# Decoder layer with self-attention, cross-attention and a top-two mixture of experts

A Trainium2 kernel in raw Bass, and a series of changes to it. Each change is traced through the code, then its result is given.

The kernel runs self-attention with 8 heads, masked cross-attention with 16 heads and a gated feed-forward over 8 experts, each stage over 16 groups of 512 tokens. Activations and weights are split into fp16 high and low halves, and `three` forms each product from three matmuls that accumulate in PSUM. Within an attention group, units flow from `scores` and `top` through `less_max`, `ex`, `flip`, `values` and `norm`, with alternating banks and buffers chosen by `u % 2`. The tensor engine multiplies and transposes, the scalar engine takes exponentials and high halves, the vector engine takes low halves, maxima and norms, and the Pool engine stages copies. Counting semaphores, one set per attention layer in `sems` and others outside it, order the hand-overs between the engines.

## The inputs

The reference program's inputs, by name, type and shape:

~~~text
x: float32 [128, 64, 128]
ctx_1024: float32 [128, 64, 128]
mask_BxSxS2_bf0: bool [128, 64, 64]
L0_attn_Wq: float32 [128, 128]
L0_attn_bq: float32 [128]
L0_attn_Wk: float32 [128, 128]
L0_attn_bk: float32 [128]
L0_attn_Wv: float32 [128, 128]
L0_attn_bv: float32 [128]
L0_attn_Wo: float32 [128, 128]
L0_attn_bo: float32 [128]
L0_xattn_Wq: float32 [128, 128]
L0_xattn_Wk: float32 [128, 128]
L0_xattn_Wv: float32 [128, 128]
L0_xattn_Wo: float32 [128, 128]
L0_ffn_W1: float32 [8, 512, 128]
L0_ffn_W2: float32 [8, 128, 512]
L0_ffn_Wr: float32 [8, 128]
~~~

## The kernel

This version passes the check below.

~~~python
import numpy as np
import concourse.bass as bass
from concourse import mybir
from contextlib import ExitStack
F32, F16, BF16, U8, U32 = (mybir.dt.float32, mybir.dt.float16, mybir.dt.bfloat16, mybir.dt.uint8, mybir.dt.uint32)
ACT = mybir.ActivationFunctionType
ALU = mybir.AluOpType
AX = mybir.AxisListType
B, S, D = 128, 64, 128
TOK = B * S
P = 128
NT = TOK // P
GT = 4
GTOK = GT * P
G = NT // GT
GB = GTOK // S
HB = GB // 2
E, DFF, FC = 8, 512, 4
EPS = 1e-5
WS = 64.0
IWS = 1.0 / WS
BIG = float(2.0 ** 100)
class Layer:
    def __init__(self, name, heads, cross, w):
        self.name, self.cross = name, cross
        self.dk = D // heads
        self.quads = heads // 4
        self.nh = self.quads * 2
        self.wq, self.wk, self.wv, self.wo = w
        self.qclasses = 4 if cross else 2
        self.masks = 8 if cross else 0
        self.qscale = IWS * float(np.float32(self.dk ** -0.5))
    def classes(self, quad):
        return 2 * (quad // 2), 2 * (quad % 2)
SELF = Layer("self", 8, False, (0, 1, 2, 3))
CROSS = Layer("cross", 16, True, (4, 5, 6, 7))
def wait(eng, sem, value):
    if isinstance(value, int) and value <= 0:
        return
    eng.wait_ge(sem, value)
def wait_apart(eng, sem, value, reached, count):
    value = value if isinstance(value, int) else eng.to_reg(value)
    eng.wait_ge(reached, count)
    wait(eng, sem, value)
def units(layer):
    return [(u // 2, u % 2) for u in range(layer.nh)]
def program(nc, x, ctx_in, mask, wstack, biases, w1, w2, wr, const, out):
    ctx = ExitStack()
    with ctx:
        def sb(name, shape, dt):
            return ctx.enter_context(nc.sbuf_tensor(name, shape, dt))
        def sem(name):
            return ctx.enter_context(nc.semaphore(name))
        X = sb("X", [P, NT, D], F32)
        ident = sb("ident", [P, P], F32)
        cst = sb("cst", [P, 24], F32)
        Wf = sb("Wf", [P, 8, D], F32)
        Wh = sb("Wh", [P, 8, D], F16)
        Wl = sb("Wl", [P, 8, D], F16)
        Wrf = sb("Wrf", [P, E], F32)
        Wrh = sb("Wrh", [P, E], F16)
        Wrl = sb("Wrl", [P, E], F16)
        bf = sb("bf", [2, 4 * D], F32)
        bh = sb("bh", [2, 4 * D], F16)
        bl = sb("bl", [2, 4 * D], F32)
        b2 = sb("b2", [P, 4 * D], F16)
        ones2 = sb("ones2", [P, GTOK], F16)
        bigI = sb("bigI", [P, P], BF16)
        negI = sb("negI", [P, P], BF16)
        W1h = sb("W1h", [P, E * DFF], F16)
        W1l = sb("W1l", [P, E * DFF], F16)
        W2h = sb("W2h", [P, E * DFF], F16)
        W2l = sb("W2l", [P, E * DFF], F16)
        wst = sb("wst", [P, E * DFF], F32)
        xth = [sb(f"xth{i}", [P, GTOK], F16) for i in range(2)]
        xtl = [sb(f"xtl{i}", [P, GTOK], F16) for i in range(2)]
        cin = [sb(f"cin{i}", [P, GT, D], F32) for i in range(2)]
        cth = [sb(f"cth{i}", [P, GTOK], F16) for i in range(2)]
        ctl = [sb(f"ctl{i}", [P, GTOK], F16) for i in range(2)]
        mraw = [sb(f"mraw{i}", [P, GB, S], U8) for i in range(2)]
        mbf = [sb(f"mbf{i}", [P, GB, S], BF16) for i in range(2)]
        qh = sb("qh", [P, GTOK], F16)
        ql = sb("ql", [P, GTOK], F16)
        qzh = [sb(f"qzh{i}", [P, GB, 4, S], F16) for i in range(2)]
        qzl = [sb(f"qzl{i}", [P, GB, 4, S], F16) for i in range(2)]
        kh = sb("kh", [P, GTOK], F16)
        kl = sb("kl", [P, GTOK], F16)
        vz = {}
        for la in (SELF, CROSS):
            for part in "hl":
                vz[la.name, part] = [sb(f"vz_{la.name}_{part}{i}", [P, 2, GT * la.quads, 2, 2, la.dk + 1], F16)
                                     for i in range(2)]
        pr = [sb(f"pr{i}", [P, 512], F32) for i in range(2)]
        pth = [sb(f"pth{i}", [P, 512], F16) for i in range(2)]
        ptl = [sb(f"ptl{i}", [P, 512], F16) for i in range(2)]
        mx = [sb(f"mx{i}", [P, 8], BF16) for i in range(2)]
        rc = [sb(f"rc{i}", [P, HB, 4], F32) for i in range(2)]
        at = [sb(f"at{i}", [P, GT, D], F32) for i in range(2)]
        ath = sb("ath", [P, GTOK], F16)
        atl = sb("atl", [P, GTOK], F16)
        xs = [sb(f"xs{i}", [P, GT, D], F32) for i in range(2)]
        z = sb("z", [P, GT, D], F32)
        z2 = sb("z2", [P, GT, D], F32)
        st = sb("st", [P, GT, 6], F32)
        mv = sb("mv", [P, GT, 2], F32)
        ve = sb("ve", [P, GT], F32)
        mhalf = sb("mhalf", [P, GT], F32)
        rstd = sb("rstd", [P, GT], F32)
        XTh = sb("XTh", [P, TOK], F16)
        XTl = sb("XTl", [P, TOK], F16)
        lg, prob, hot0, hot1 = (wst[:, n * NT * E:(n + 1) * NT * E].rearrange("p (t e) -> p t e", e=E) for n in range(4))
        hot = (hot0, hot1)
        rt = wst[:, 4 * NT * E:4 * NT * E + 7 * NT].rearrange("p (r t) -> p r t", t=NT)
        gate = sb("gate", [P, G, E, GT], F32)
        kzh, kzl = ([XTh[:, n * 4 * GTOK:(n + 1) * 4 * GTOK].rearrange("p (b c s) -> p b c s", b=GB, c=4) for n in (m, m + 1)]
                    for m in (0, 2))
        s32 = pr + [xs[i][:].rearrange("p t d -> p (t d)") for i in range(2)]
        sh = pth + xth
        sl = ptl + xtl
        bank = [ctx.enter_context(nc.psum_tensor(f"bank{i}", [P, 512], F32)) for i in range(8)]
        SC, TB, PVB, M0, M1 = bank[0:2], bank[2:4], bank[4:6], bank[6], bank[7]
        ld_x = [sem("ld_x0"), sem("ld_x1")]
        ld_w, ld_w1, ld_w2 = sem("ld_w"), sem("ld_w1"), sem("ld_w2")
        pool_ready, prep, wh_done, w1_split, w2_split = (sem(n) for n in "pool_ready prep wh_done w1_split w2_split".split())
        var_eps = sem("var_eps")
        ld_c = [sem("ld_c0"), sem("ld_c1")]
        ld_m = [sem("ld_m0"), sem("ld_m1")]
        mask_done = sem("mask_done")
        NAMES = ("xs xt xh xl ct ch cl q qh ql k kh klo kl kz v vh vl s mx inj ex t ph pl pv rc nm at ah al o zz st mv rs fin").split()
        sems = {la.name: {n: sem(f"{la.name}_{n}") for n in NAMES} for la in (SELF, CROSS)}
        r_xt, r_xh, r_xl, r_lg, r_lc = sem("r_xt"), sem("r_xh"), sem("r_xl"), sem("r_lg"), sem("r_lc")
        r_xs, r_sub, r_ex = sem("r_xs"), sem("r_sub"), sem("r_ex")
        f_h, f_si, f_sl, f_y, f_ac, f_st, f_mv, f_rs, f_fin, stored = (sem(n) for n in (
            "f_h f_si f_sl f_y f_ac f_st f_mv f_rs f_fin stored").split())
        block = ctx.enter_context(nc.Block())
        x_v = x.rearrange("b s d -> (b s) d").rearrange("(g t p) d -> g p t d", t=GT, p=P)
        c_v = ctx_in.rearrange("b s d -> (b s) d").rearrange("(g t p) d -> g p t d", t=GT, p=P)
        o_v = out.rearrange("b s d -> (b s) d").rearrange("(g t p) d -> g p t d", t=GT, p=P)
        m_v = mask.rearrange("(g b) q k -> g q b k", b=GB)
        def over_groups(eng, body):
            body(0, 0, True, False)
            with eng.Fori(0, (G - 2) // 2) as j:
                body(2 * j + 1, 1, False, False)
                body(2 * j + 2, 0, False, False)
            body(G - 1, 1, False, True)
        def expert_loop(eng, expert):
            def rest(g):
                with eng.Fori(1, E // 2) as j:
                    expert(g, 2 * j, 0, False, False)
                    expert(g, 2 * j + 1, 1, False, False)
            expert(0, 0, 0, True, True)
            expert(0, 1, 1, False, False)
            rest(0)
            with eng.Fori(1, G) as g:
                expert(g, 0, 0, False, True)
                expert(g, 1, 1, False, False)
                rest(g)
        def vsrc(la, b2_, jp):
            return M0[S * b2_:S * b2_ + S, :].rearrange("p (n j c d) -> p n j c d", j=2, c=2, d=la.dk)[:, :, jp]
        def vdst(la, part, i, b2_, jp):
            return vz[la.name, part][i][S * jp:S * jp + S, b2_, :, jp, :, 0:la.dk]
        @block.sync
        def _(sp):
            sp.dma_start(ident[:], const[:, 0:P]).then_inc(ld_w, 16)
            sp.dma_start(cst[:], const[:, P:P + 24]).then_inc(ld_w, 16)
            sp.dma_start(Wf[:], wstack.rearrange("w p d -> p w d")).then_inc(ld_w, 16)
            sp.dma_start(Wrf[:], wr).then_inc(ld_w, 16)
            sp.dma_start(bf[0:1, :], biases).then_inc(ld_w, 16)
            sp.dma_start(bf[1:2, :], biases).then_inc(ld_w, 16)
            for g in range(2):
                sp.dma_start(X[:, g * GT:(g + 1) * GT, :], x_v[g]).then_inc(ld_x[g], 16)
            with sp.Fori(1, G // 2) as j:
                for i in range(2):
                    wait_apart(sp, ld_x[i], 16 * j, ld_x[i], 16)
                    sp.dma_start(X[:, bass.ds((2 * j + i) * GT, GT), :], x_v[bass.ds(2 * j + i, 1)].rearrange("o p t d -> p (o t) d")).then_inc(ld_x[i], 16)
            sp.dma_start(wst[:], w1).then_inc(ld_w1, 16)
            for g in range(2):
                sp.dma_start(cin[g][:], c_v[g]).then_inc(ld_c[g], 16)
                for c in range(2):
                    sp.dma_start(mraw[g][S * c:S * c + S], m_v[g]).then_inc(ld_m[g], 16)
            sp.wait_ge(w1_split, 2)
            sp.dma_start(wst[:], w2).then_inc(ld_w2, 16)
            sc = sems["cross"]
            with sp.Fori(1, G // 2) as j:
                for i in range(2):
                    wait_apart(sp, sc["ct"], 2 * j + i - 1, ld_x[i], 16)
                    sp.dma_start(cin[i][:], c_v[bass.ds(2 * j + i, 1)].rearrange("o p t d -> p (o t) d")).then_inc(ld_c[i], 16)
                    wait_apart(sp, mask_done, 2 * j + i - 1, ld_x[i], 16)
                    for c in range(2):
                        sp.dma_start(mraw[i][S * c:S * c + S], m_v[bass.ds(2 * j + i, 1)].rearrange("o q b k -> q (o b) k")).then_inc(ld_m[i], 16)
            with sp.Fori(0, G) as g:
                wait_apart(sp, f_fin, g + 1, ld_x[0], 16)
                sp.dma_start(o_v[bass.ds(g, 1)].rearrange("o p t d -> p (o t) d"), z[:]).then_inc(stored, 16)
            sp.wait_ge(stored, 16 * G)
        @block.gpsimd
        def _(pool):
            nc.gpsimd.memset(ones2[:], 1.0).then_inc(pool_ready, 1)
            nc.gpsimd.memset(mhalf[:], -0.5).then_inc(pool_ready, 1)
            nc.gpsimd.memset(b2[:], 0.0).then_inc(pool_ready, 1)
            zeroed = [nc.gpsimd.memset(v[:].rearrange("p a b c d e -> p (a b c d e)"), 0.0).then_inc(pool_ready, 1)
                      for pair in vz.values() for v in pair]
            pool.wait_ge(pool_ready, 3 + len(zeroed))
            for la in (SELF, CROSS):
                for v in vz[la.name, "h"]:
                    for jp in range(2):
                        for par in range(2):
                            nc.gpsimd.memset(v[S * jp:S * jp + S, par, :, jp, :, la.dk:la.dk + 1], WS).then_inc(pool_ready, 1)
            def stage(g, i, done, transposed):
                wait_apart(pool, transposed, g - 1, pool_ready, POOL_READY)
                nc.gpsimd.tensor_copy(xs[i][:], X[:, bass.ds(g * GT, GT), :]).then_inc(done, 1)
            def inv_std(g, stats_done, before, done):
                wait_apart(pool, stats_done, g + 1, pool_ready, POOL_READY)
                nc.gpsimd.tensor_scalar(ve[:], mv[:, :, 1], EPS, None, ALU.add).then_inc(var_eps, 1)
                pool.wait_ge(var_eps, before + g + 1)
                nc.gpsimd.tensor_tensor(rstd[:], ve[:], mhalf[:], ALU.pow).then_inc(done, 1)
            def convert(g, i):
                wait_apart(pool, ld_m[i], 16 * (g - i) + 32, pool_ready, POOL_READY)
                if not isinstance(g, int) or g >= 2:
                    wait_apart(pool, sems["cross"]["s"], (g - 1) * CROSS.nh, pool_ready, POOL_READY)
                nc.gpsimd.tensor_copy(mbf[i][:], mraw[i][:]).then_inc(mask_done, 1)
            def attention(la, before):
                s = sems[la.name]
                def ahead(g, i):
                    if not la.cross:
                        wait_apart(pool, ld_x[i], 8 * (g - i) + 16, pool_ready, POOL_READY)
                    stage(g, i, s["xs"], s["xt"])
                    if la.cross:
                        convert(g, i)
                def body(g, i, first, last):
                    if not last:
                        ahead(g + 1, 1 - i)
                    if not first:
                        inv_std(g - 1, s["mv"], before, s["rs"])
                ahead(0, 0)
                over_groups(pool, body)
                inv_std(G - 1, s["mv"], before, s["rs"])
            pool.wait_ge(pool_ready, POOL_READY)
            attention(SELF, 0)
            pool.wait_ge(sems["self"]["fin"], G)
            attention(CROSS, G)
            pool.wait_ge(sems["cross"]["fin"], G)
            for g in range(2):
                nc.gpsimd.tensor_copy(xs[g][:], X[:, g * GT:(g + 1) * GT, :]).then_inc(r_xs, 1)
            with pool.Fori(1, G // 2) as j:
                for i in range(2):
                    wait_apart(pool, r_xt, 2 * j + i - 1, pool_ready, POOL_READY)
                    nc.gpsimd.tensor_copy(xs[i][:], X[:, bass.ds((2 * j + i) * GT, GT), :]).then_inc(r_xs, 1)
            with pool.Fori(0, G) as g:
                inv_std(g, f_mv, 2 * G, f_rs)
        @block.tensor
        def _(pe):
            def three(out_, l, r, start=True, stop=True, last_inc=None, **kw):
                (lh, ll), (rh, rl) = l, r
                nc.tensor.matmul(out_, lh, rh, start=start, stop=False, **kw)
                nc.tensor.matmul(out_, lh, rl, start=False, stop=False, **kw)
                return nc.tensor.matmul(out_, ll, rh, start=False, stop=stop, **kw)
            def attention(la):
                s = sems[la.name]
                us = units(la)
                W = 4 * (la.dk + 1)
                def XT(g, i):
                    pe.wait_ge(s["xs"], g + 1)
                    wait(pe, s["vl"], g)
                    for t in range(GT):
                        m = nc.tensor.transpose(M0[:, t * P:(t + 1) * P], xs[i][:, t, :], ident[:])
                    m.then_inc(s["xt"], 1)
                def CT(g, i):
                    pe.wait_ge(ld_c[i], 8 * (g - i) + 16)
                    wait(pe, s["zz"], g - 2)
                    for t in range(GT):
                        m = nc.tensor.transpose(M1[:, t * P:(t + 1) * P], cin[i][:, t, :], ident[:])
                    m.then_inc(s["ct"], 1)
                def proj(out_, w, r, bias, done):
                    m = three(out_, (Wh[:, w, :], Wl[:, w, :]), r, stop=bias is None)
                    if bias is not None:
                        m = nc.tensor.matmul(out_, b2[:, bias * D:(bias + 1) * D], ones2[:], start=False, stop=True)
                    m.then_inc(done, 1)
                def Qp(g, i):
                    pe.wait_ge(s["xl"], g + 1)
                    proj(M0[:], la.wq, (xth[i][:], xtl[i][:]), None if la.cross else 0, s["q"])
                def Kp(g, i):
                    if la.cross:
                        pe.wait_ge(s["cl"], g + 1)
                        proj(M1[:], la.wk, (cth[i][:], ctl[i][:]), None, s["k"])
                    else:
                        wait(pe, s["zz"], g - 2)
                        proj(M1[:], la.wk, (xth[i][:], xtl[i][:]), 1, s["k"])
                def Vp(g, i):
                    pe.wait_ge(s["ql"], g + 1)
                    src = (cth[i], ctl[i]) if la.cross else (xth[i], xtl[i])
                    for t in range(GT):
                        c = slice(t * P, (t + 1) * P)
                        m = three(M0[:, c], (src[0][:, c], src[1][:, c]), (Wh[:, la.wv, :], Wl[:, la.wv, :]), stop=la.cross)
                        if not la.cross:
                            m = nc.tensor.matmul(M0[:, c], ones2[:, 0:P], b2[:, 2 * D:3 * D], start=False, stop=True)
                    m.then_inc(s["v"], 1)
                def scores(g, u, i):
                    n = g * la.nh + u
                    quad, half = us[u]
                    qc, kc = la.classes(quad)
                    wait(pe, s["ex"], n - 1)
                    if u == 0:
                        pe.wait_ge(s["kl"], g + 1)
                        pe.wait_ge(s["kz"], g + 1)
                    bnk = SC[u % 2]
                    if la.cross:
                        if u == 0:
                            pe.wait_ge(mask_done, g + 1)
                        nc.tensor.matmul(bnk[:].rearrange("p (b j k) -> p b j k", b=HB, j=2), bigI[:],
                                         mbf[i][:, half * HB:(half + 1) * HB, :].unsqueeze(2).to_broadcast([P, HB, 2, S]),
                                         start=True, stop=False, skip_group_check=True)
                    for b in range(HB):
                        bb = half * HB + b
                        l = [q[i][:, bb, qc:qc + 2, :].rearrange("p c s -> p (c s)") for q in (qzh, qzl)]
                        r = [k[i][:, bb, kc:kc + 2, :].rearrange("p c s -> p (c s)") for k in (kzh, kzl)]
                        m = three(bnk[:, b * P:(b + 1) * P], l, r, start=b == 0 and not la.cross, stop=False, skip_group_check=True)
                    m.then_inc(s["s"], 1)
                def less_max(g, u):
                    pe.wait_ge(s["mx"], g * la.nh + u + 1)
                    nc.tensor.matmul(SC[u % 2][:].rearrange("p (r k) -> p r k", k=S), negI[:],
                                     mx[u % 2][:].unsqueeze(2).to_broadcast([P, 8, S]),
                                     start=False, stop=True, skip_group_check=True).then_inc(s["inj"], 1)
                def flip(g, u, i):
                    n = g * la.nh + u
                    pe.wait_ge(s["ex"], n + 1)
                    wait(pe, s["pl"], n - 1)
                    for b in range(HB):
                        m = nc.tensor.transpose(TB[u % 2][:, b * P:(b + 1) * P], pr[u % 2][:, b * P:(b + 1) * P], ident[:])
                    m.then_inc(s["t"], 1)
                def values(g, u, i):
                    n = g * la.nh + u
                    quad, half = us[u]
                    pe.wait_ge(s["pl"], n + 1)
                    wait(pe, s["nm"], n - 1)
                    if u == 0:
                        pe.wait_ge(s["vl"], g + 1)
                    for b in range(HB):
                        bb = half * HB + b
                        c = slice(b * P, (b + 1) * P)
                        v = [vz[la.name, part][i][:, bb % 2, (bb // 2) * la.quads + quad].rearrange("p j c d -> p (j c d)") for part in "hl"]
                        m = three(PVB[u % 2][:, b * W:(b + 1) * W], (pth[u % 2][:, c], ptl[u % 2][:, c]), v)
                    m.then_inc(s["pv"], 1)
                def AT(g, i):
                    pe.wait_ge(s["nm"], (g + 1) * la.nh)
                    pe.wait_ge(s["kl"], min(g + 3, G) if isinstance(g, int) else g + 3)
                    for t in range(GT):
                        m = nc.tensor.transpose(M1[:, t * P:(t + 1) * P], at[i][:, t, :], ident[:])
                    m.then_inc(s["at"], 1)
                def O(g, i):
                    pe.wait_ge(s["al"], g + 1)
                    for t in range(GT):
                        c = slice(t * P, (t + 1) * P)
                        m = three(M1[:, c], (ath[:, c], atl[:, c]), (Wh[:, la.wo, :], Wl[:, la.wo, :]), stop=la.cross)
                        if not la.cross:
                            m = nc.tensor.matmul(M1[:, c], ones2[:, 0:P], b2[:, 3 * D:4 * D], start=False, stop=True)
                    m.then_inc(s["o"], 1)
                def body(g, i, first, last):
                    for u in range(la.nh):
                        if u == slot(la, "O") and not first:
                            O(g - 1, 1 - i)
                        if u + 1 < la.nh:
                            less_max(g, u + 1)
                        elif not last:
                            less_max(g + 1, 0)
                        if u > 0:
                            values(g, u - 1, i)
                        elif not first:
                            values(g - 1, la.nh - 1, 1 - i)
                        flip(g, u, i)
                        if u + 2 < la.nh:
                            scores(g, u + 2, i)
                        elif not last:
                            scores(g + 1, u + 2 - la.nh, 1 - i)
                        if not last:
                            if u == slot(la, "XT"):
                                XT(g + 1, 1 - i)
                            if la.cross and u == slot(la, "CT"):
                                CT(g + 1, 1 - i)
                            if u == slot(la, "QK"):
                                Qp(g + 1, 1 - i)
                                Kp(g + 1, 1 - i)
                            if u == slot(la, "V"):
                                Vp(g + 1, 1 - i)
                        if u == slot(la, "AT") and not first:
                            AT(g - 1, 1 - i)
                XT(0, 0)
                if la.cross:
                    CT(0, 0)
                Qp(0, 0)
                Kp(0, 0)
                Vp(0, 0)
                scores(0, 0, 0)
                scores(0, 1, 0)
                less_max(0, 0)
                over_groups(pe, body)
                values(G - 1, la.nh - 1, 1)
                AT(G - 1, 1)
                O(G - 1, 1)
            pe.wait_ge(prep, PREP)
            attention(SELF)
            pe.wait_ge(sems["self"]["fin"], G)
            attention(CROSS)
            pe.wait_ge(sems["cross"]["fin"], G)
            pe.wait_ge(prep, PREP)
            def route(g, i):
                tb, lb = bank[i], bank[2 + i]
                pe.wait_ge(r_xs, g + 1)
                for t in range(GT):
                    m = nc.tensor.transpose(tb[:, t * P:(t + 1) * P], xs[i][:, t, :], ident[:])
                m.then_inc(r_xt, 1)
                pe.wait_ge(r_xl, g + 1)
                for t in range(GT):
                    rows = [q[:, bass.ds(g * GTOK + t * P, P)] for q in (XTh, XTl)]
                    m = three(lb[:, t * E:(t + 1) * E], rows, (Wrh[:], Wrl[:]))
                m.then_inc(r_lg, 1)
                pe.wait_ge(r_lc, g + 1)
            with pe.Fori(0, G // 2) as j:
                route(2 * j, 0)
                route(2 * j + 1, 1)
            H, Y = bank[0:4], bank[4:6]
            def up(g, e, f):
                n = g * (E * FC) + e * FC + f
                wait(pe, f_si, n - 3)
                cols = bass.ds(e * DFF + f * P, P)
                rows = [q[:, bass.ds(g * GTOK, GTOK)] for q in (XTh, XTl)]
                three(H[f][:], (W1h[:, cols], W1l[:, cols]), rows).then_inc(f_h, 1)
            def down(g, e, f, par):
                n = g * (E * FC) + e * FC + f
                pe.wait_ge(f_sl, n + 1)
                if f == 0:
                    wait(pe, f_ac, g * E + e - 1)
                cols = bass.ds((e * FC + f) * D, D)
                for t in range(GT):
                    c = slice(t * P, (t + 1) * P)
                    m = three(Y[par][:, c], (sh[f][:, c], sl[f][:, c]), (W2h[:, cols], W2l[:, cols]),
                              start=(f == 0 and t == 0), stop=(f == FC - 1), skip_group_check=True)
                if f == FC - 1:
                    m.then_inc(f_y, 1)
            def expert(g, e, par, first, head):
                for f in range(FC):
                    up(g, e, f)
                    if f >= 2:
                        down(g, e, f - 2, par)
                    elif head and not first:
                        down(g - 1, E - 1, f + 2, 1 - par)
                    elif not first:
                        down(g, e - 1, f + 2, 1 - par)
            pe.wait_ge(w1_split, 2)
            pe.wait_ge(w2_split, 2)
            expert_loop(pe, expert)
            down(G - 1, E - 1, 2, 1)
            down(G - 1, E - 1, 3, 1)
        @block.scalar
        def _(act):
            act.wait_ge(ld_w, 96)
            nc.scalar.activation(Wh[:], Wf[:], ACT.Copy, scale=WS).then_inc(wh_done, 1)
            def attention(la):
                s = sems[la.name]
                us = units(la)
                def xh(g, i):
                    act.wait_ge(s["xt"], g + 1)
                    nc.scalar.activation(xth[i][:], M0[:], ACT.Copy).then_inc(s["xh"], 1)
                def ch(g, i):
                    act.wait_ge(s["ct"], g + 1)
                    nc.scalar.activation(cth[i][:], M1[:], ACT.Copy).then_inc(s["ch"], 1)
                def qkh(g, i):
                    act.wait_ge(s["q"], g + 1)
                    nc.scalar.activation(qh[:], M0[:], ACT.Copy, scale=la.qscale).then_inc(s["qh"], 1)
                    act.wait_ge(s["k"], g + 1)
                    nc.scalar.activation(kh[:], M1[:], ACT.Copy, scale=IWS).then_inc(s["kh"], 1)
                    act.wait_ge(s["qh"], g + 1)
                    for c in range(la.qclasses):
                        nc.scalar.activation(qzh[i][:, :, c, :], qh[:].rearrange("p (b s) -> p b s", b=GB), ACT.Copy,
                                             scale=cst[:, la.masks + c:la.masks + c + 1])
                    act.wait_ge(s["kh"], g + 1)
                    for c in range(4):
                        m = nc.scalar.activation(kzh[i][:, :, c, :], kh[:].rearrange("p (b s) -> p b s", b=GB), ACT.Copy,
                                                 scale=cst[:, la.masks + 4 + c:la.masks + 5 + c])
                    m.then_inc(s["kz"], 1)
                def vh(g, i):
                    act.wait_ge(s["v"], g + 1)
                    for b2_ in range(2):
                        for jp in range(2):
                            m = nc.scalar.activation(vdst(la, "h", i, b2_, jp), vsrc(la, b2_, jp), ACT.Copy)
                    m.then_inc(s["vh"], 1)
                def ex(g, u):
                    act.wait_ge(s["inj"], g * la.nh + u + 1)
                    nc.scalar.activation(pr[u % 2][:], SC[u % 2][:], ACT.Exp).then_inc(s["ex"], 1)
                def ph(g, u):
                    act.wait_ge(s["t"], g * la.nh + u + 1)
                    nc.scalar.activation(pth[u % 2][:], TB[u % 2][:], ACT.Copy).then_inc(s["ph"], 1)
                def ah(g):
                    act.wait_ge(s["at"], g + 1)
                    nc.scalar.activation(ath[:], M1[:], ACT.Copy).then_inc(s["ah"], 1)
                def body(g, i, first, last):
                    for u in range(la.nh):
                        if u + 1 < la.nh:
                            ex(g, u + 1)
                        elif not last:
                            ex(g + 1, 0)
                        ph(g, u)
                        if not last:
                            if u == slot(la, "XT"):
                                xh(g + 1, 1 - i)
                            if la.cross and u == slot(la, "CT"):
                                ch(g + 1, 1 - i)
                            if u == slot(la, "QK"):
                                qkh(g + 1, 1 - i)
                            if u == slot(la, "V"):
                                vh(g + 1, 1 - i)
                        if u == slot(la, "AT") and not first:
                            ah(g - 1)
                xh(0, 0)
                if la.cross:
                    ch(0, 0)
                qkh(0, 0)
                vh(0, 0)
                ex(0, 0)
                over_groups(act, body)
                ah(G - 1)
            act.wait_ge(pool_ready, POOL_READY)
            attention(SELF)
            attention(CROSS)
            def route(g, i):
                act.wait_ge(r_xt, g + 1)
                nc.scalar.activation(XTh[:, bass.ds(g * GTOK, GTOK)], bank[i][:], ACT.Copy).then_inc(r_xh, 1)
            with act.Fori(0, G // 2) as j:
                route(2 * j, 0)
                route(2 * j + 1, 1)
            act.wait_ge(r_sub, 1)
            nc.scalar.activation(prob, lg, ACT.Exp).then_inc(r_ex, 1)
            def silu(g, e, f):
                n = g * (E * FC) + e * FC + f
                act.wait_ge(f_h, n + 1)
                wait(act, f_sl, n - 3)
                nc.scalar.activation(s32[f][:], bank[f][:], ACT.Silu, scale=IWS)
                nc.scalar.activation(sh[f][:], bank[f][:], ACT.Silu, scale=IWS).then_inc(f_si, 1)
            def expert(g, e, par, first, head):
                for f in range(FC):
                    silu(g, e, f)
            expert_loop(act, expert)
        @block.vector
        def _(dve):
            links = [0]
            def link(ins):
                links[0] += 1
                ins.then_inc(prep, 1)
                dve.wait_ge(prep, links[0])
            dve.wait_ge(ld_w, 96)
            dve.wait_ge(pool_ready, POOL_READY)
            dve.wait_ge(wh_done, 1)
            link(nc.vector.scalar_tensor_tensor(out=Wl[:], in0=Wf[:], scalar=WS, in1=Wh[:], op0=ALU.mult, op1=ALU.subtract))
            link(nc.vector.tensor_scalar(Wrh[:], Wrf[:], WS, None, ALU.mult))
            link(nc.vector.scalar_tensor_tensor(out=Wrl[:], in0=Wrf[:], scalar=WS, in1=Wrh[:], op0=ALU.mult, op1=ALU.subtract))
            link(nc.vector.tensor_scalar(bigI[:], ident[:], -BIG, None, ALU.mult))
            link(nc.vector.tensor_scalar(negI[:], ident[:], -1.0, None, ALU.mult))
            link(nc.vector.tensor_scalar(bh[:], bf[:], WS, None, ALU.mult))
            link(nc.vector.scalar_tensor_tensor(out=bl[:], in0=bf[:], scalar=WS, in1=bh[:], op0=ALU.mult, op1=ALU.subtract))
            link(nc.vector.tensor_scalar(bf[:], bl[:], ident[0:2, 1:2], None, ALU.mult))
            link(nc.vector.scalar_tensor_tensor(out=b2[0:2, :], in0=bh[:], scalar=ident[0:2, 0:1], in1=bf[:], op0=ALU.mult, op1=ALU.add))
            assert links[0] == PREP
            def split_w(dst_h, dst_l, ready, done):
                dve.wait_ge(ready, 16)
                nc.vector.tensor_scalar(dst_h[:], wst[:], WS, None, ALU.mult).then_inc(done, 1)
                dve.wait_ge(done, 1)
                nc.vector.scalar_tensor_tensor(out=dst_l[:], in0=wst[:], scalar=WS, in1=dst_h[:], op0=ALU.mult, op1=ALU.subtract).then_inc(done, 1)
            def attention(la):
                s = sems[la.name]
                us = units(la)
                W = 4 * (la.dk + 1)
                def low(dst, psum, high, scale, done):
                    nc.vector.scalar_tensor_tensor(out=dst, in0=psum, scalar=scale, in1=high, op0=ALU.mult, op1=ALU.subtract).then_inc(done, 1)
                def xl(g, i):
                    dve.wait_ge(s["xh"], g + 1)
                    nc.vector.tensor_tensor(xtl[i][:], M0[:], xth[i][:], ALU.subtract).then_inc(s["xl"], 1)
                def cl(g, i):
                    dve.wait_ge(s["ch"], g + 1)
                    nc.vector.tensor_tensor(ctl[i][:], M1[:], cth[i][:], ALU.subtract).then_inc(s["cl"], 1)
                def qkl(g, i):
                    dve.wait_ge(s["qh"], g + 1)
                    low(ql[:], M0[:], qh[:], la.qscale, s["ql"])
                    dve.wait_ge(s["kh"], g + 1)
                    low(kl[:], M1[:], kh[:], IWS, s["klo"])
                    dve.wait_ge(s["ql"], g + 1)
                    for c in range(la.qclasses):
                        nc.vector.tensor_scalar(qzl[i][:, :, c, :], ql[:].rearrange("p (b s) -> p b s", b=GB),
                                                cst[:, la.masks + c:la.masks + c + 1], None, ALU.mult)
                    dve.wait_ge(s["klo"], g + 1)
                    for c in range(4):
                        m = nc.vector.tensor_scalar(kzl[i][:, :, c, :], kl[:].rearrange("p (b s) -> p b s", b=GB),
                                                    cst[:, la.masks + 4 + c:la.masks + 5 + c], None, ALU.mult)
                    m.then_inc(s["kl"], 1)
                def vl(g, i):
                    dve.wait_ge(s["vh"], g + 1)
                    for b2_ in range(2):
                        for jp in range(2):
                            m = nc.vector.tensor_tensor(vdst(la, "l", i, b2_, jp), vsrc(la, b2_, jp), vdst(la, "h", i, b2_, jp), ALU.subtract)
                    m.then_inc(s["vl"], 1)
                def top(g, u):
                    n = g * la.nh + u
                    dve.wait_ge(s["s"], n + 1)
                    nc.vector.tensor_reduce(mx[u % 2][:], SC[u % 2][:].rearrange("p (r k) -> p r k", k=S), AX.X, ALU.max).then_inc(s["mx"], 1)
                def pl(g, u):
                    dve.wait_ge(s["ph"], g * la.nh + u + 1)
                    nc.vector.tensor_tensor(ptl[u % 2][:], TB[u % 2][:], pth[u % 2][:], ALU.subtract).then_inc(s["pl"], 1)
                def norm(g, u, i):
                    n = g * la.nh + u
                    quad, half = us[u]
                    dve.wait_ge(s["pv"], n + 1)
                    pv = PVB[u % 2][:, 0:HB * W].rearrange("p (b jc e) -> p b jc e", b=HB, jc=4)
                    nc.vector.reciprocal(rc[u % 2][:], pv[:, :, :, la.dk]).then_inc(s["rc"], 1)
                    dve.wait_ge(s["rc"], n + 1)
                    for c in range(2):
                        for b2_ in range(2):
                            rows = slice(S * c, S * c + S)
                            src = PVB[u % 2][rows, 0:HB * W].rearrange("p (t b j c e) -> p t b j c e", t=HB // 2, b=2, j=2, c=2)[:, :, b2_, :, c, 0:la.dk]
                            r = rc[u % 2][rows].rearrange("p (t b) (j c) -> p t b j c", b=2, c=2)[:, :, b2_, :, c].unsqueeze(3).to_broadcast([S, HB // 2, 2, la.dk])
                            dst = at[i][S * b2_:S * b2_ + S, half * 2:half * 2 + 2, :].rearrange(
                                "p t (c n j e) -> p t c n j e", c=2, n=la.quads, j=2)[:, :, c, quad]
                            m = nc.vector.tensor_tensor(dst, src, r, ALU.mult)
                    m.then_inc(s["nm"], 1)
                def al(g):
                    dve.wait_ge(s["ah"], g + 1)
                    nc.vector.tensor_tensor(atl[:], M1[:], ath[:], ALU.subtract).then_inc(s["al"], 1)
                def xg(g):
                    return X[:, bass.ds(g * GT, GT), :]
                def stats(g):
                    dve.wait_ge(s["o"], g + 1)
                    nc.vector.scalar_tensor_tensor(out=z[:], in0=M1[:].rearrange("p (t d) -> p t d", t=GT), scalar=IWS, in1=xg(g),
                                                   op0=ALU.mult, op1=ALU.add).then_inc(s["zz"], 1)
                    dve.wait_ge(s["zz"], g + 1)
                    layer_stats(s["st"], s["mv"], g)
                def finish(g):
                    layer_norm(s["rs"], g, xg(g), s["fin"])
                def body(g, i, first, last):
                    for u in range(la.nh):
                        if u == slot(la, "O") and not first:
                            stats(g - 1)
                        if u > 0:
                            norm(g, u - 1, i)
                        elif not first:
                            norm(g - 1, la.nh - 1, 1 - i)
                        pl(g, u)
                        if u + 2 < la.nh:
                            top(g, u + 2)
                        elif not last:
                            top(g + 1, u + 2 - la.nh)
                        if not last:
                            if u == slot(la, "XT"):
                                xl(g + 1, 1 - i)
                            if la.cross and u == slot(la, "CT"):
                                cl(g + 1, 1 - i)
                            if u == slot(la, "QK"):
                                qkl(g + 1, 1 - i)
                            if u == slot(la, "V"):
                                vl(g + 1, 1 - i)
                        if u == slot(la, "AT") and not first:
                            al(g - 1)
                        if u == slot(la, "O") and not first:
                            finish(g - 1)
                xl(0, 0)
                if la.cross:
                    cl(0, 0)
                qkl(0, 0)
                vl(0, 0)
                top(0, 0)
                top(0, 1)
                over_groups(dve, body)
                norm(G - 1, la.nh - 1, 1)
                al(G - 1)
                stats(G - 1)
                finish(G - 1)
            def layer_stats(st_sem, mv_sem, g):
                for t in range(GT):
                    m = nc.vector.bn_stats(st[:, t, :], z[:, t, :])
                m.then_inc(st_sem, 1)
                wait_apart(dve, st_sem, g + 1, prep, PREP)
                for t in range(GT):
                    m = nc.vector.bn_aggr(mv[:, t, :], st[:, t, :])
                m.then_inc(mv_sem, 1)
            def layer_norm(rs_sem, g, dst, done):
                dve.wait_ge(rs_sem, g + 1)
                for t in range(GT):
                    m = nc.vector.tensor_scalar(dst[:, t, :], z[:, t, :], mv[:, t, 0:1], rstd[:, t:t + 1], ALU.subtract, ALU.mult)
                m.then_inc(done, 1)
            attention(SELF)
            split_w(W1h, W1l, ld_w1, w1_split)
            split_w(W2h, W2l, ld_w2, w2_split)
            attention(CROSS)
            def route(g, i):
                dve.wait_ge(r_xh, g + 1)
                cols = bass.ds(g * GTOK, GTOK)
                nc.vector.tensor_tensor(XTl[:, cols], bank[i][:], XTh[:, cols], ALU.subtract).then_inc(r_xl, 1)
                dve.wait_ge(r_lg, g + 1)
                nc.vector.tensor_scalar(lg[:, bass.ds(g * GT, GT), :], bank[2 + i][:, 0:GT * E].rearrange("p (t e) -> p t e", t=GT),
                                        IWS, None, ALU.mult).then_inc(r_lc, 1)
            with dve.Fori(0, G // 2) as j:
                route(2 * j, 0)
                route(2 * j + 1, 1)
            dve.wait_ge(r_lc, G)
            def each(v):
                return v.unsqueeze(2).to_broadcast([P, NT, E])
            link(nc.vector.tensor_reduce(rt[:, 0], lg, AX.X, ALU.max))
            nc.vector.tensor_tensor(lg, lg, each(rt[:, 0]), ALU.subtract).then_inc(r_sub, 1)
            dve.wait_ge(r_ex, 1)
            link(nc.vector.tensor_reduce(rt[:, 1], prob, AX.X, ALU.add))
            link(nc.vector.reciprocal(rt[:, 2], rt[:, 1]))
            link(nc.vector.tensor_tensor(prob, prob, each(rt[:, 2]), ALU.mult))
            rank = cst[:, 16:24].unsqueeze(1).to_broadcast([P, NT, E])
            for k in range(2):
                top, first = rt[:, 3 + k], rt[:, 5 + k]
                link(nc.vector.tensor_reduce(top, prob, AX.X, ALU.max))
                link(nc.vector.tensor_tensor(hot[k], prob, each(top), ALU.is_equal))
                link(nc.vector.tensor_tensor(hot[k], hot[k], rank, ALU.mult))
                link(nc.vector.tensor_reduce(first, hot[k], AX.X, ALU.min))
                link(nc.vector.tensor_tensor(hot[k], rank, each(first), ALU.is_equal))
                if k == 0:
                    link(nc.vector.scalar_tensor_tensor(out=prob, in0=hot[k], scalar=-2.0, in1=prob, op0=ALU.mult, op1=ALU.add))
            link(nc.vector.tensor_tensor(rt[:, 0], rt[:, 3], rt[:, 4], ALU.add))
            link(nc.vector.reciprocal(rt[:, 1], rt[:, 0]))
            for k in range(2):
                link(nc.vector.scalar_tensor_tensor(out=rt[:, 5 + k], in0=rt[:, 3 + k], scalar=IWS, in1=rt[:, 1], op0=ALU.mult, op1=ALU.mult))
                link(nc.vector.tensor_tensor(hot[k], hot[k], each(rt[:, 5 + k]), ALU.mult))
            link(nc.vector.tensor_tensor(gate[:].rearrange("p g e t -> p g t e"), hot[0].rearrange("p (g t) e -> p g t e", t=GT),
                                         hot[1].rearrange("p (g t) e -> p g t e", t=GT), ALU.add))
            def low(g, e, f):
                n = g * (E * FC) + e * FC + f
                dve.wait_ge(f_si, n + 1)
                nc.vector.tensor_tensor(sl[f][:], s32[f][:], sh[f][:], ALU.subtract).then_inc(f_sl, 1)
            def add(g, e, par, fresh):
                m_ = g * E + e
                dve.wait_ge(f_y, m_ + 1)
                if not fresh:
                    dve.wait_ge(f_ac, m_)
                for t in range(GT):
                    base = X[:, bass.ds(g * GT + t, 1), :].rearrange("p o d -> p (o d)") if fresh else z2[:, t, :]
                    gcol = gate[:].rearrange("p g e t -> p (g e t)")[:, bass.ds((g * E + e) * GT + t, 1)]
                    m = nc.vector.scalar_tensor_tensor(out=z2[:, t, :], in0=bank[4 + par][:, t * P:(t + 1) * P], scalar=gcol,
                                                       in1=base, op0=ALU.mult, op1=ALU.add)
                m.then_inc(f_ac, 1)
            def out_norm(g):
                dve.wait_ge(f_ac, (g + 1) * E)
                for t in range(GT):
                    m = nc.vector.bn_stats(st[:, t, :], z2[:, t, :])
                m.then_inc(f_st, 1)
                wait_apart(dve, f_st, g + 1, prep, PREP)
                for t in range(GT):
                    m = nc.vector.bn_aggr(mv[:, t, :], st[:, t, :])
                m.then_inc(f_mv, 1)
            def out_fin(g):
                wait(dve, stored, g * 16)
                dve.wait_ge(f_rs, g + 1)
                for t in range(GT):
                    m = nc.vector.tensor_scalar(z[:, t, :], z2[:, t, :], mv[:, t, 0:1], rstd[:, t:t + 1], ALU.subtract, ALU.mult)
                m.then_inc(f_fin, 1)
            def expert(g, e, par, first, head):
                low(g, e, 0)
                low(g, e, 1)
                if head and not first:
                    add(g - 1, E - 1, 1 - par, False)
                    out_norm(g - 1)
                elif not head:
                    add(g, e - 1, 1 - par, isinstance(e, int) and e == 1)
                low(g, e, 2)
                if head and not first:
                    out_fin(g - 1)
                low(g, e, 3)
            expert_loop(dve, expert)
            add(G - 1, E - 1, 1, False)
            out_norm(G - 1)
            out_fin(G - 1)
POOL_READY = 8 + 4 * 4 + 3
PREP = 9
SLOTS = {"self": {"XT": 0, "QK": 1, "V": 2, "AT": 2, "O": 3},
         "cross": {"XT": 0, "CT": 1, "QK": 2, "V": 3, "AT": 4, "O": 6}}
def slot(la, what):
    return SLOTS[la.name][what]
def kernel(x, ctx_1024, mask_BxSxS2_bf0, L0_attn_Wq, L0_attn_bq, L0_attn_Wk, L0_attn_bk, L0_attn_Wv, L0_attn_bv, L0_attn_Wo,
           L0_attn_bo, L0_xattn_Wq, L0_xattn_Wk, L0_xattn_Wv, L0_xattn_Wo, L0_ffn_W1, L0_ffn_W2, L0_ffn_Wr):
    import concourse.bacc as bacc
    from concourse.bass_utils import run_bass_kernel_spmd
    def by_head_pair(w, la):
        w = np.asarray(w).reshape(la.quads, 2, 2, la.dk, D)
        return w.transpose(2, 0, 1, 3, 4).reshape(D, D)
    wstack = np.stack([np.asarray(w) for w in (
        L0_attn_Wq, L0_attn_Wk, L0_attn_Wv, by_head_pair(L0_attn_Wo, SELF),
        np.asarray(L0_xattn_Wq).T, np.asarray(L0_xattn_Wk).T, np.asarray(L0_xattn_Wv).T, by_head_pair(np.asarray(L0_xattn_Wo).T, CROSS))])
    biases = np.concatenate([np.asarray(b) for b in (L0_attn_bq, L0_attn_bk, L0_attn_bv, L0_attn_bo)]).reshape(1, 4 * D)
    const = np.zeros((P, P + 24), np.float32)
    const[:, 0:P] = np.eye(P)
    for la in (SELF, CROSS):
        head = np.arange(P) // la.dk
        quad, pair, second = head // 4, head % 4 // 2, head % 2
        for c in range(4):
            const[:, P + la.masks + c] = 2 * (quad // 2) + second == c
            const[:, P + la.masks + 4 + c] = 2 * (quad % 2) + pair == c
    const[:, P + 16:P + 24] = np.arange(E) - E
    arrays = {
        "x": np.asarray(x), "ctx_in": np.asarray(ctx_1024), "mask": np.asarray(mask_BxSxS2_bf0),
        "wstack": wstack, "biases": biases,
        "w1": np.asarray(L0_ffn_W1).reshape(E * DFF, D).T,
        "w2": np.asarray(L0_ffn_W2).reshape(E, D, FC, P).transpose(3, 0, 2, 1).reshape(P, E * FC * D),
        "wr": np.asarray(L0_ffn_Wr).T, "const": const,
    }
    nc = bacc.Bacc("TRN2", target_bir_lowering=False, num_devices=1)
    feeds, args = {}, []
    for name, a in arrays.items():
        feeds[f"{name}_dram"] = np.ascontiguousarray(a)
        args.append(nc.dram_tensor(f"{name}_dram", a.shape, mybir.dt.from_np(a.dtype), kind="ExternalInput").ap())
    args.append(nc.dram_tensor("out_dram", (B, S, D), F32, kind="ExternalOutput").ap())
    program(nc, *args)
    return run_bass_kernel_spmd(nc, [feeds], core_ids=[0]).results[0]["out_dram"]
~~~

## The check

Each version is built for the chip and then run in the instruction-level simulator with its race detector on. The run must end, and the outputs must be finite and agree with the reference within bounds. A version can fail by a data race (a PSUM bank conflict among them), a semaphore race, a deadlock, NaN or inf, wrong values, a read of memory that it has not written, or a refusal by the build. The simulator fills memory that was never written with NaN and refuses most reads of bytes that still belong to an earlier tile.

## Change 1, to the kernel above

~~~diff
--- before.py
+++ after.py
@@ -313,7 +313,7 @@
                         bb = half * HB + b
                         l = [q[i][:, bb, qc:qc + 2, :].rearrange("p c s -> p (c s)") for q in (qzh, qzl)]
                         r = [k[i][:, bb, kc:kc + 2, :].rearrange("p c s -> p (c s)") for k in (kzh, kzl)]
-                        m = three(bnk[:, b * P:(b + 1) * P], l, r, start=b == 0 and not la.cross, stop=False, skip_group_check=True)
+                        m = three(bnk[:, b * P:(b + 1) * P], l, r, start=not la.cross, skip_group_check=True)
                     m.then_inc(s["s"], 1)
                 def less_max(g, u):
                     pe.wait_ge(s["mx"], g * la.nh + u + 1)
~~~

In `scores`, the self layer now passes `start=True` to the first matmul of every block `b` instead of only `b == 0`, and each `three` call in both layers now ends with `stop=True`. Two things are to be checked: whether the written-bits of all four blocks of `bnk` are still set when `less_max` accumulates with `start=False`, and whether `less_max` may add to `bnk` after a group ended with `stop=True`.

`three` gives `start` to its first matmul only, so in the self layer each of the four blocks of `bnk` begins with a start. `bnk` is one 2 KiB bank, and each block writes 128 of its 512 columns on all quadrants. The Trainium skill's page "PSUM — Partial Sum Buffer" states that a start clears the bits of the whole bank in the written quadrants and keeps the data. After block 3 only columns 384 to 511 have bits set. The stop flag has no observable effect on hardware by the same page, so it does not forbid the add there, and the matmuls of `scores` and `less_max` pass `skip_group_check=True`.

`top` reads intact scores. `less_max` with `start=False` then overwrites columns 0 to 383 with the negated maximum. `ex` yields exp(-max) for all 64 keys of a row. For a maximum above 17.4 this is under half of fp16's smallest subnormal, 2^-24, so `pth`, `ptl` and the sum in column `la.dk` are zero. `nc.vector.reciprocal(rc[u % 2][:], pv[:, :, :, la.dk])` then writes inf, into `rc1` for odd units. Rows with moderate maxima get 64 equal weights.

Verdict: it produces NaN or inf.

Result: the version produced NaN or inf.

~~~text
NonfiniteError: rc1 has 16 nonfinite elements, 0.390625%
~~~

## Change 2, to the kernel above

~~~diff
--- before.py
+++ after.py
@@ -389,6 +389,9 @@
                 Qp(0, 0)
                 Kp(0, 0)
                 Vp(0, 0)
+                XT(1, 1)
+                if la.cross:
+                    CT(1, 1)
                 scores(0, 0, 0)
                 scores(0, 1, 0)
                 less_max(0, 0)
@@ -468,15 +471,16 @@
                     nc.scalar.activation(qh[:], M0[:], ACT.Copy, scale=la.qscale).then_inc(s["qh"], 1)
                     act.wait_ge(s["k"], g + 1)
                     nc.scalar.activation(kh[:], M1[:], ACT.Copy, scale=IWS).then_inc(s["kh"], 1)
+                def classes(g, i, part):
                     act.wait_ge(s["qh"], g + 1)
-                    for c in range(la.qclasses):
-                        nc.scalar.activation(qzh[i][:, :, c, :], qh[:].rearrange("p (b s) -> p b s", b=GB), ACT.Copy,
-                                             scale=cst[:, la.masks + c:la.masks + c + 1])
                     act.wait_ge(s["kh"], g + 1)
-                    for c in range(4):
-                        m = nc.scalar.activation(kzh[i][:, :, c, :], kh[:].rearrange("p (b s) -> p b s", b=GB), ACT.Copy,
-                                                 scale=cst[:, la.masks + 4 + c:la.masks + 5 + c])
-                    m.then_inc(s["kz"], 1)
+                    for c in part:
+                        src, dst, c = (qh, qzh[i], c) if c < 4 else (kh, kzh[i], c - 4)
+                        k = la.masks + c + (0 if src is qh else 4)
+                        m = nc.scalar.activation(dst[:, :, c, :], src[:].rearrange("p (b s) -> p b s", b=GB), ACT.Copy,
+                                                 scale=cst[:, k:k + 1])
+                    if part[-1] == 7:
+                        m.then_inc(s["kz"], 1)
                 def vh(g, i):
                     act.wait_ge(s["v"], g + 1)
                     for b2_ in range(2):
~~~

The change adds `XT(1, 1)`, and for the cross layer `CT(1, 1)`, to the tensor engine's prologue, and moves the class copies of `qkh` into a new function `classes`. Two things are to be checked: whether each group's transposes into `M0` and counts of `s["xt"]` match what `xh` and `xl` consume, and whether `qzh` and `kzh` are filled and `s["kz"]` raised for each group before `scores`.

The tensor engine's prologue now runs `XT(1, 1)` after `Vp(0, 0)`. Its waits are met: Pool's `ahead(1, 1)` raises `xs` to 2, and `vl(0, 0)` raises `vl` to 1. `body(0, ...)` would run `XT(1, 1)` again at `u == 0`, so from there `xt` would run one ahead of what `xh` waits for. That is a second fault, but `body` comes only after `scores(0, 0, 0)`.

On the scalar engine, `qkh` now ends after raising `kh`. The class copies and `m.then_inc(s["kz"], 1)` sit inside `classes`, while the prologue calls `xh`, `qkh`, `vh` and `ex` (and `ch` in the cross layer), and `body` calls `ex`, `ph`, `xh`, `ch`, `qkh`, `vh` and `ah`. So `kz` stays at 0.

In `scores(0, 0, 0)` the wait for `kl` at 1 passes and `pe.wait_ge(s["kz"], g + 1)` needs 1 against 0. The tensor engine stops before `less_max(0, 0)`, so `ex(0, 0)` waits for `inj` at 1. `top(0, 0)` waits for `s` at 1, Pool's `inv_std(0, ...)` for `mv` at 1, and the sync engine for `w1_split` at 2. No engine can move.

Verdict: it deadlocks.

Result: the version deadlocked.

~~~text
DeadlockException: Deadlock detected!
simulate(): machine quiescent with 66 timeline(s) still parked — deadlock:
  core 0 I-111: parked on SemWait { wait: SyncWait { sync_type: semaphore, id: 108, ant_name: Some("w1_split"), wait_mode: sem_ge_imm, wait_value: Some(2), wait_reg: None }, receive_overhead_ns: 0 }
  core 0 I-237: parked on SemWait { wait: SyncWait { sync_type: semaphore, id: 150, ant_name: Some("self_mv"), wait_mode: sem_ge_reg, wait_value: None, wait_reg: Some("Pool_tmp_222") }, receive_overhead_ns: 35 }
  core 0 I-239: parked on DeviceAcquire { device: Engine { engine: Pool, component: WAIT_STAGE }, role: OTHER, parts: DeviceParts { mask: 65535, mode: 0 } }
  core 0 I-242: parked on DeviceAcquire { device: Engine { engine: Pool, component: WAIT_STAGE }, role: OTHER, parts: DeviceParts { mask: 65535, mode: 0 } }
[cut]
~~~

## Change 3, to the kernel above

~~~diff
--- before.py
+++ after.py
@@ -519,6 +519,7 @@
                 over_groups(act, body)
                 ah(G - 1)
             act.wait_ge(pool_ready, POOL_READY)
+            act.wait_ge(prep, PREP)
             attention(SELF)
             attention(CROSS)
             def route(g, i):
~~~

The scalar engine now also waits for `prep` to reach `PREP` before it starts `attention(SELF)`. Two things are to be checked: whether the vector engine can issue all its increments of `prep` up to `PREP` without anything that the scalar engine does after this wait, and whether `prep`, which later `link` calls raise further, still satisfies the wait whenever the scalar engine reaches it.

The vector engine first waits for `ld_w` at 96, `pool_ready` at `POOL_READY` and `wh_done` at 1. Six DMAs of 16 each, which the sync engine issues first, give 96. Pool's memsets give 3 + 8 + 16 = 27, equal to `8 + 4 * 4 + 3`, and wait only on Pool's own first 11. `wh_done` comes from the activation into `Wh`, which the scalar engine issues before the new wait. Nine `link` calls follow, from `Wl` to `b2`, each waiting only for its own increment, so `prep` reaches `PREP` = 9 with nothing needed from behind the scalar engine's wait.

The tenth `link` stands after `dve.wait_ge(r_lc, G)`. Reaching `r_lc` at 16 requires the vector engine's `route`, which waits for `r_xh`, and the scalar engine raises `r_xh` only after both attention layers. So `prep` stands at exactly 9 when the new wait passes. Later links raise it to 31 without lowering it. The first work behind the wait, `xh(0, 0)`, needs `xt` from a tensor engine that itself begins with `pe.wait_ge(prep, PREP)`.

Verdict: it passes the check.

Result: the version passed the check.
